# A change to a kernel

A Trainium2 kernel in Tile. Each change is traced through the code before it is run; then its result is given, and at the end why.

## The inputs

From the reference program:

~~~python
kernel_name = 'mk_conv_preact_d4_conv_nchw128_4a3cc7'
~~~

The reference program's inputs, by name, type and shape:

~~~text
x: float32 [8, 128, 64, 64]
L0_conv_conv_w: float32 [64, 64, 3, 3]
L0_conv_conv_b: float32 [64]
L0_conv_expand_w: float32 [64, 128]
L0_conv_concat_w: float32 [128, 64]
L0_conv_concat_b: float32 [64]
L0_conv_ln_g: float32 [64]
L0_conv_ln_b: float32 [64]
L0_conv_in_w: float32 [64, 256]
L0_conv_in_b: float32 [256]
L0_conv_conv1d_w: float32 [3, 128]
L0_conv_conv1d_b: float32 [128]
L0_conv_xproj_w: float32 [128, 36]
L0_conv_dt_w: float32 [4, 128]
L0_conv_dt_b: float32 [128]
L0_conv_A_log: float32 [128, 16]
L0_conv_D_ssm: float32 [128]
L0_conv_out_w: float32 [128, 64]
L0_conv_out_b: float32 [64]
L1_conv_w_down: float32 [128, 128, 9]
L1_conv_w_up: float32 [128, 128, 9]
L1_conv_w_right: float32 [128, 128, 9]
L1_conv_w_left: float32 [128, 128, 9]
L2_conv_w1: float32 [128, 128, 5, 1]
L2_conv_w3: float32 [128, 1, 3, 1]
L2_conv_w4: float32 [128, 3, 1, 8]
L3_conv_offset_w: float32 [27, 128, 3, 3]
L3_conv_offset_b: float32 [27]
L3_conv_dcn_w: float32 [128, 128, 3, 3]
L3_conv_dcn_b: float32 [128]
L3_conv_gamma: float32 [128]
L3_conv_beta: float32 [128]
~~~

## The kernel

This version passes the check below. Parts that the changes do not touch are left out, as marked.

~~~python
from contextlib import ExitStack
import numpy as np
import concourse.bass as bass
import concourse.tile as tile
from concourse import mybir
from concourse._compat import with_exitstack
from concourse.masks import make_identity
F32 = mybir.dt.float32
I32 = mybir.dt.int32
AF = mybir.ActivationFunctionType
ALU = mybir.AluOpType
PSUM = bass.MemoryType.PSUM
DRAM = bass.MemoryType.DRAM
P = 128
B, C, H, W = 8, 128, 64, 64
HW = H * W
NB2 = B // 2
GC, D, DI, N, R, KC = 64, 64, 128, 16, 4, 3
T = 512
TR = T // W
NCH = HW // T
READY = 16 * (NB2 * HW // (2 * T)) + 26
GOT = 6
KK = 9
SIDE = H + 3
DEEP = H + 4
NT = HW // P
@with_exitstack
def conv_preact_kernel(ctx: ExitStack, tc: tile.TileContext, a: dict, out: bass.AP):
# ... lines 30 to 32 left out
    const = ctx.enter_context(tc.tile_pool(name="const", bufs=1))
    dram = ctx.enter_context(tc.tile_pool(name="dram", bufs=1, space=DRAM))
    ident = const.tile([P, P], F32, name="ident")
    make_identity(nc, ident)
    gmat = const.tile([P, P], F32, name="gmat")
# ... lines 38 to 47 left out
    eps = const.tile([P, 1], F32, name="eps")
    nc.gpsimd.memset(eps, 1e-5)
    x1d = [dram.tile([C, HW], F32, name=f"x1d{b}") for b in range(B)]
    x2d = [dram.tile([C, HW], F32, name=f"x2d{b}") for b in range(B)]
    od = [dram.tile([C, HW], F32, name=f"od{b}") for b in range(B)]
    x3d = [dram.tile([C, HW], F32, name=f"x3d{b}") for b in range(B)]
    cd = [dram.tile([P, T], F32, name=f"cd{c}") for c in range(B * HW // (4 * T))]
    tables = [dram.tile([SIDE * DEEP, 2 * C], F32, name=f"table{b}") for b in range(B)]
    norm1 = const.tile([P, B, 2], F32, name="norm1")
    norm2 = {}
    with tc.tile_pool(name="x", bufs=1) as xp, tc.tile_pool(name="l1w", bufs=1) as wd, tc.tile_pool(
        name="l1ps", bufs=1, space=PSUM
    ) as pl:
        X = xp.tile([P, HW, NB2], F32, name="X")
# ... lines 62 to 73 left out
        st = const.tile([P, B * NCH, 6], F32, name="bn_st")
        with tc.tile_pool(name="l2w", bufs=1) as wp, tc.tile_pool(name="l2", bufs=2) as w2, tc.tile_pool(
            name="l3", bufs=2
        ) as w3, tc.tile_pool(name="l2ps", bufs=2, space=PSUM) as p2, tc.tile_pool(
            name="l3ps", bufs=3, space=PSUM
        ) as p3, tc.manual_schedule():
            st2 = [const.tile([P, NCH, 6], F32, name=f"st2_{b}") for b in range(B)]
            one = propagate(tc, a, wd, pl, X)
            next(one)
            for part in exchange(tc, w3, x1d, x2d, norm1, X, st2):
                if part >= 1:
                    next(one)
                    next(one)
            two = Layer2(tc, a, ident, gmat, eps, x2d, x3d, tables, norm2, wp, w2, p2)
            three = Layer3(tc, a, ident, tables, od, st, wp, w3, p3)
            def norm_of(b):
                n = group_norm(tc, w2, p2, gmat, eps, st2[b], "l2a")
                keep = const.tile([P, 2], F32, name=f"norm2_{b}")
                for i in range(2):
                    nc.vector.tensor_copy(keep[:, i : i + 1], n[i])
                norm2[b] = keep[:, 0:1], keep[:, 1:2]
            for b in range(NB2):
                norm_of(b)
            late = residual(tc, w3, x1d, x2d, X, st2, norm_of)
            plans = {}
            for b in range(B):
                for when, what in sorted(two.plan(b).items()):
                    n = b * two.TICKS + when
                    if b == NB2:
                        n = (b + 1) * two.TICKS - (two.TICKS - 5 - when) // 2
                    plans.setdefault(n, []).extend(what)
            last = NB2 * two.TICKS + 30
            for n in range(min(plans), (B + 1) * two.TICKS):
                b, i = n // two.TICKS - 1, n % two.TICKS
                if b >= 0:
                    three.tick(b, i, two.done[b], 2 if n < last else 0)
                for f in plans.pop(n, ()):
                    f()
# ... lines 112 to 114 left out
                elif n < last:
                    if n % 3:
                        next(one, None)
                else:
                    if n == last:
                        run(one)
                        three.bank = pl
                    if n < last + 12 or n % 3 == 0:
                        if next(late, True) and not three.more:
                            size = 3 * 4 * C
                            flat = X.rearrange("p h b -> p (h b)")
                            for i in range(HW * NB2 // size):
                                piece = flat[:, i * size : (i + 1) * size]
                                three.more.append(piece.rearrange("p (k q c) -> p k q c", k=3, c=C))
# ... lines 129 to 133 left out
def borders(tc, X, tables):
    nc = tc.nc
    zero = X[0:DEEP, HW - C // NB2 :, :].rearrange("p h b -> p (h b)")
    nc.vector.memset(zero, 0.0)
    for b in range(B):
# ... lines 139 to 148 left out
def layer0(tc, a, ident, gmat, x_in, x1d, cd, norm1, X, pl):
    nc = tc.nc
    CH = 2 * T
    CR = CH // W
    NCK = HW // CH
    with ExitStack() as ctx:
        wp = ctx.enter_context(tc.tile_pool(name="l0w", bufs=1))
        temps = ExitStack()
        tp = temps.enter_context(tc.tile_pool(name="l0t", bufs=1))
        pu = ctx.enter_context(tc.tile_pool(name="l0u", bufs=1, space=PSUM))
        py = ctx.enter_context(tc.tile_pool(name="l0y", bufs=1, space=PSUM))
        pg = ctx.enter_context(tc.tile_pool(name="l0g", bufs=2, space=PSUM))
        def load(name, shape, *parts, pool=wp):
            t = pool.tile(shape, F32, name=name)
            for sl, src in parts:
                nc.sync.dma_start(t[sl], src)
            return t
        early_x = X.rearrange("p h b -> p (h b)")[:, 0:HW]
        for i in range(4):
            part = slice(i * HW // 4, (i + 1) * HW // 4)
            nc.sync.dma_start(early_x[:, part], x_in[0][:, part])
        ALL, LO, HI = slice(0, P), slice(0, 64), slice(64, P)
        both = lambda src: ((LO, src), (HI, src))
# ... lines 172 to 191 left out
        a_neg = wp.tile([P, 8, 2], F32, name="a_neg")
# ... lines 193 to 196 left out
        with tc.manual_schedule():
            nc.vector.tensor_add(out_b, out_b, concat_b)
            eps = wp.tile([P, 1], F32, name="eps0")
            nc.gpsimd.memset(eps, 1e-5)
            def ps_g(name):
                return pg.tile([P, T], F32, tag="g", name=name)
            avg = wp.tile([P, P], F32, name="avg")
            xa = wp.tile([P, CR + 2, W], F32, name="xa")
# ... lines 205 to 209 left out
            ec = wp.tile([D, D], F32, name="ec")
            nc.vector.tensor_copy(ec, ps[LO, 0:D])
            row = wp.tile([D, 1], F32, name="row")
            nc.vector.reduce_sum(row, ec, axis=mybir.AxisListType.X)
            nc.vector.tensor_scalar_mul(row, row, -1.0 / D)
            ecc = wp.tile([D, D], F32, name="ecc")
# ... lines 216 to 218 left out
            cbc = wp.tile([P, 1], F32, name="cbc")
# ... lines 220 to 227 left out
            w_k = wp.tile([P, KC, DI], F32, name="w_k")
# ... lines 229 to 231 left out
            b_xc = wp.tile([DI, KC], F32, name="b_xc")
# ... lines 233 to 238 left out
            w_dt = wp.tile([DI, DI], F32, name="w_dt")
            nc.vector.tensor_copy(w_dt, ps[:, 0:DI])
            w_bc = wp.tile([DI, 4, 32], F32, name="w_bc")
# ... lines 242 to 247 left out
            n_of = tp.tile([P, 32], F32, name="n_of")
# ... lines 249 to 251 left out
            m_bc = wp.tile([P, 16, 8], F32, name="m_bc")
            nc.vector.tensor_copy(m_bc, n_of[:, 0:8].unsqueeze(1).to_broadcast([P, 16, 8]))
            m_bc = m_bc.rearrange("p d n -> p (d n)")
            m_y = wp.tile([P, 2, 32], F32, name="m_y")
# ... lines 256 to 265 left out
            w2 = ctx.enter_context(tc.tile_pool(name="l0", bufs=2))
            def norm_at(when, st, gm, rs, name):
                box = {}
                def gather():
                    mv = box["mv"] = w2.tile([P, 2], F32, name=f"mv_{name}")
                    nc.vector.bn_aggr(mv, st().rearrange("p a s -> p (a s)"))
                def mean():
                    mv = box["mv"]
                    ps = ps_g("ps_gn")
                    nc.tensor.matmul(ps[:, 0:1], lhsT=gmat, rhs=mv[:, 0:1], start=True, stop=True)
                    nc.vector.tensor_copy(gm, ps[:, 0:1])
                    dm = box["dm"] = w2.tile([P, 3], F32, name=f"{name}_dm")
                    nc.vector.tensor_sub(dm[:, 0:1], mv[:, 0:1], gm)
                    nc.vector.scalar_tensor_tensor(
                        dm[:, 1:2], dm[:, 0:1], dm[:, 0:1], mv[:, 1:2], ALU.mult, ALU.add
                    )
                def variance():
                    dm = box["dm"]
                    ps = ps_g("ps_gv")
                    nc.tensor.matmul(ps[:, 0:1], lhsT=gmat, rhs=dm[:, 1:2], start=True, stop=True)
                    nc.vector.tensor_copy(dm[:, 2:3], ps[:, 0:1])
                    variances.append((dm[:, 2:3], rs))
                for i, f in enumerate((gather, mean, variance)):
                    at(when + i, f)
            def negate():
                nc.scalar.activation(a_neg, a_neg, AF.Exp)
                nc.vector.tensor_scalar_mul(a_neg, a_neg, -1.0)
            total = B * NCK
            norm0 = {}
            S = {}
            events, first = {}, {}
            variances = []
            def logs(halves):
                for e, ln in halves:
                    nc.scalar.activation(ln, e, AF.Ln, bias=1.0)
                for v, _ in variances:
                    nc.scalar.activation(v, v, AF.Ln, bias=eps)
                nc.scalar.preload_act_table_set("exp_and_others")
                for v, rs in variances:
                    nc.scalar.activation(rs, v, AF.Exp, scale=-0.5)
                variances.clear()
            def at(when, what):
                events.setdefault(when, []).append(what)
            def ahead(when, what):
                first.setdefault(when, []).append(what)
            def plan_stats(b, t0, gap):
                st = w2.tile([P, 8, 6], F32, name="st0")
                n0 = norm0.setdefault(b, {})
                own = w2.tile([P, 4], F32, name="norm0", bufs=B)
                def part(i):
                    xs = w2.tile([P, T], F32, name="x_st", bufs=1)
                    nc.sync.dma_start(xs, x_in[b][:, i * T : (i + 1) * T])
                    at_next = lambda: nc.vector.bn_stats(st[:, i, :], xs)
                    return at_next
                n0["gm"], n0["rs"], n0["shift"] = (own[:, i : i + 1] for i in range(3))
                def shift():
                    nc.vector.scalar_tensor_tensor(n0["shift"], n0["gm"], -1.0, n0["rs"], ALU.mult, ALU.mult)
                def scale():
                    for name, w in (("ecc", ecc), ("ec", ec)):
                        own = n0[name] = w2.tile([D, 2, D], F32, name=f"{name}_b")
                        nc.vector.tensor_scalar_mul(own, w.unsqueeze(1).to_broadcast([D, 2, D]), n0["rs"][LO])
                def fold():
                    gm = n0["gm"]
                    for name, bias in (("ecc", cbc), ("ec", out_b)):
                        own = n0[name]
                        ps = ps_g("ps_fold")
                        nc.tensor.matmul(
                            ps[:, 0:1], lhsT=own.rearrange("p i d -> p (i d)"), rhs=gm[LO], start=True, stop=True
                        )
                        n0[name, "b"] = w2.tile([P, 1], F32, name=f"{name}_bias")
                        nc.vector.tensor_sub(n0[name, "b"], bias, ps[:, 0:1])
                def own_part(i):
                    nc.vector.bn_stats(st[:, i, :], early_x[:, i * T : (i + 1) * T])
                for i in range(8):
                    if b == 0:
                        at(t0 + gap * i, lambda i=i: own_part(i))
                        continue
                    box = {}
                    at(t0 + gap * i, lambda i=i, box=box: box.update(f=part(i)))
                    at(t0 + gap * i + gap - 1, lambda box=box: box["f"]())
                norm_at(t0 + 8 * gap, lambda: st, n0["gm"], n0["rs"], "n0")
                at(t0 + 8 * gap + 20, shift)
                at(64 * b - 42, scale)
                at(64 * b - 41, fold)
            def plan_chunk(c):
                b, g = c // NCK, c % NCK
                r0 = g * CR
                t0 = 16 * c
                s = S[c] = {}
                lo, hi = max(0, r0 - 1), min(H, r0 + CR + 1)
                first = lo - (r0 - 1)
                rows = slice(first, first + hi - lo)
                n0 = norm0.setdefault(b, {})
                def load_x():
                    nc.sync.dma_start(
                        xa[LO, 0:CR, :], x_in[b][LO, g * CH : (g + 1) * CH].rearrange("p (r w) -> p r w", w=W)
                    )
                def t_product():
                    n0 = norm0[b]
                    ps = ps_g("ps_t")
                    for h, sl in enumerate((LO, HI)):
                        nc.tensor.matmul(ps[sl, :], lhsT=n0["ecc"][:, 0, :], rhs=xa[LO, 8 * h : 8 * h + 8, :], start=True, stop=True)
                    q = s["q"] = w2.tile([P, KC - 1 + T], F32, name="q")
                    s["sq"] = w2.tile([P, T], F32, name="sq", bufs=1)
                    nc.scalar.activation(s["sq"], ps, AF.Square, bias=n0["ecc", "b"])
                    nc.scalar.activation(q[:, KC - 1 :], ps, AF.Identity, bias=n0["ecc", "b"])
                def t_var():
                    ps = ps_g("ps_var")
                    nc.tensor.matmul(ps, lhsT=avg, rhs=s["sq"], start=True, stop=True)
                    nc.scalar.copy(s["sq"], ps)
                    variances.append((s["sq"], s["sq"]))
                def t_norm():
                    q = s["q"]
                    if g == 0:
                        nc.gpsimd.memset(q[LO, 0 : KC - 1], 0.0)
                    nc.gpsimd.tensor_mul(q[:, KC - 1 :], q[:, KC - 1 :], s["sq"])
                def t_edge():
                    q = s["q"]
                    if g:
                        nc.scalar.copy(q[LO, 0 : KC - 1], S[c - 1]["q"][HI, T:])
                    nc.scalar.copy(q[HI, 0 : KC - 1], q[LO, T:])
                def xs_product():
                    q = s["q"]
                    s["xc"] = w2.tile([DI, 2, T], F32, name="xc", bufs=3)
                    ps = [ps_g("ps_x") for _ in range(2)]
                    for k in range(KC):
                        for h, sl in enumerate((LO, HI)):
                            nc.tensor.matmul(
                                ps[h], lhsT=w_k[sl, k, :], rhs=q[sl, k : k + T], start=(k == 0), stop=(k == KC - 1)
                            )
                    for h in range(2):
                        edge = KC - 1 if g == 0 and h == 0 else 0
                        x = s["xc"][:, h]
                        nc.scalar.activation(x[:, edge:], ps[h][:, edge:], AF.Silu, bias=b_xc[:, 2:3])
                        for i in range(edge):
                            nc.scalar.activation(x[:, i : i + 1], ps[h][:, i : i + 1], AF.Silu, bias=b_xc[:, i : i + 1])
                def z_product():
                    q = s["q"]
                    s["zs"] = w2.tile([DI, 2, T], F32, name="zs")
                    ps = [ps_g("ps_z") for _ in range(2)]
                    for h, sl in enumerate((LO, HI)):
                        nc.tensor.matmul(ps[h], lhsT=in_w[sl, DI:], rhs=q[sl, KC - 1 :], start=True, stop=True)
                    for h in range(2):
                        nc.scalar.activation(s["zs"][:, h], ps[h], AF.Silu, bias=in_b[:, 1:2])
                def v_product(h):
                    if h == 0:
                        for name in ("e", "rv", "w"):
                            s[name] = w2.tile([DI, 2, T], F32, name=name, bufs=1)
                    ps = ps_g("ps_v")
                    nc.tensor.matmul(ps, lhsT=w_dt, rhs=s["xc"][:, h], start=True, stop=True)
                    nc.scalar.activation(s["e"][:, h], ps, AF.Abs, bias=dt_b)
                    nc.scalar.activation(s["rv"][:, h], ps, AF.Relu, bias=dt_b)
                def v_exp():
                    e, w = s["e"], s["w"]
                    nc.scalar.activation(e, e, AF.Exp, scale=-1.0)
                    nc.scalar.activation(w, e, AF.Identity, bias=1.0)
                    nc.scalar.activation(w, w, AF.Identity, bias=1.0, scale=-1.0)
                def v_round():
                    nc.gpsimd.tensor_add(s["w"], s["e"], s["w"])
                def v_log():
                    logs([(s["e"], s["e"])])
                def v_sum(h, part):
                    w = s["w"][:, h]
                    if part == 0:
                        for name in ("dt", "u"):
                            s[name, h] = w2.tile([DI, T], F32, name=name)
                        nc.gpsimd.tensor_add(w, w, s["e"][:, h])
                        nc.gpsimd.tensor_add(s["dt", h], w, s["rv"][:, h])
                    else:
                        nc.gpsimd.tensor_mul(s["u", h], s["dt", h], s["xc"][:, h])
                def bc_product(h):
                    ps = ps_g("ps_bc")
                    nc.tensor.matmul(ps, lhsT=w_bc, rhs=s["xc"][:, h], start=True, stop=True)
                    s["bc", h] = w2.tile([P, T], F32, name="bc", bufs=1)
                    nc.scalar.copy(s["bc", h], ps)
                def spread(h, j, to):
                    rows = slice(32 * j, 32 * j + 32)
                    nc.tensor.matmul(to, lhsT=m_bc[rows], rhs=s["bc", h][rows], start=True, stop=True)
                def c_spread(h):
                    s["C", h] = w2.tile([P, 2, T], F32, name="C")
                    ps = [ps_g("ps_C") for _ in range(2)]
                    for k in range(2):
                        spread(h, k, ps[k])
                    for k in range(2):
                        nc.scalar.copy(s["C", h][:, k], ps[k])
                def b_spread(h):
                    s["B", h] = pu.tile([P, 2, T], F32, name="B_ps")
                    for k in range(2):
                        spread(h, 2 + k, s["B", h][:, k])
                def y_gate(h):
                    y = s["y", h] = s["xc"][:, h]
                    nc.vector.scalar_tensor_tensor(y, y, d_ssm, s["ps_y", h], ALU.mult, ALU.add)
                def y_mul(h):
                    y = s["y", h]
                    nc.gpsimd.tensor_mul(y, y, s["zs"][:, h])
                def load_again():
                    s["xr"] = w2.tile([P, CR + 2, W], F32, name="xr", bufs=1)
                    nc.sync.dma_start(s["xr"][:, rows, :], x_in[b].rearrange("p (r w) -> p r w", w=W)[:, lo:hi, :])
                def normalize():
                    n0 = norm0[b]
                    nc.scalar.activation(
                        xa[HI, rows, :], s["xr"][HI, rows, :], AF.Identity, bias=n0["shift"][HI], scale=n0["rs"][HI]
                    )
                taps = [4] + [k for k in range(9) if k != 4]
                def conv_taps(ks, r0=r0, own=s):
                    if 4 in ks:
                        own["ps_c"] = ps_g("ps_c") if own is s else pl.tile([P, T], F32, tag="ps_l1", name="ps_e")
                    for k in ks:
                        dy, dx = k // 3 - 1, k % 3 - 1
                        for h, sl in enumerate((HI, LO)):
                            q0 = r0 + 8 * h
                            o0, o1 = max(0, -(q0 + dy)), min(TR, H - q0 - dy)
                            c0, c1 = max(0, -dx), min(W, W - dx)
                            nc.tensor.matmul(
                                own["ps_c"].rearrange("p (r w) -> p r w", w=W)[sl, o0:o1, c0:c1],
                                lhsT=conv[HI, k, :],
                                rhs=xa[HI, 1 + 8 * h + o0 + dy : 1 + 8 * h + o1 + dy, c0 + dx : c1 + dx],
                                start=(k == 4), stop=(k == taps[-1]),
                            )
                    if taps[-1] in ks and own is s:
                        for h, sl in enumerate((HI, LO)):
                            nc.scalar.activation(
                                s["res"][HI, h], s["ps_c"][sl], AF.Relu, bias=conv_b[sl]
                            )
                def y_product():
                    n0 = norm0[b]
                    s["res"] = w2.tile([P, 2, T], F32, name="res", bufs=1)
                    ps = ps_g("ps_o")
                    x = s["xr"][LO, 1 : 1 + CR, :].rearrange("p (h r) w -> p h (r w)", h=2)
                    for h, sl in enumerate((LO, HI)):
                        nc.tensor.matmul(ps[sl], lhsT=n0["ec"][:, 0, :], rhs=x[:, h], start=True, stop=False)
                    for h, sl in enumerate((LO, HI)):
                        nc.tensor.matmul(ps[sl], lhsT=out_w, rhs=s["y", h], start=False, stop=True)
                    for h, sl in enumerate((LO, HI)):
                        nc.scalar.activation(s["res"][LO, h], ps[sl], AF.Relu, bias=n0["ec", "b"][sl])
                def out_add():
                    res = s["res"]
                    xr = s["xr"][:, 1 : 1 + CR, :].rearrange("p r w -> p (r w)")
                    res = res.rearrange("p h t -> p (h t)")
                    nc.gpsimd.tensor_add(res, res, xr)
                def keep_x():
                    nc.scalar.copy(X[:, g * CH : (g + 1) * CH, b], s["res"].rearrange("p h t -> p (h t)"))
                def norm_x(part):
                    if part == 0:
                        n0["shift1"] = w2.tile([P, 1], F32, name="shift1")
                        nc.vector.scalar_tensor_tensor(
                            n0["shift1"], norm1[:, b, 0:1], -1.0, norm1[:, b, 1:2], ALU.mult, ALU.mult
                        )
                    v = X[:, part * CH : (part + 1) * CH, b]
                    nc.scalar.activation(v, v, AF.Identity, bias=n0["shift1"], scale=norm1[:, b, 1:2])
                early = {}
                eb = b + NB2
                def early_load():
                    nc.sync.dma_start(
                        xa[HI, rows, :], x_in[eb].rearrange("p (r w) -> p r w", w=W)[HI, lo:hi, :]
                    )
                def early_norm():
                    v, n1 = xa[HI, rows, :], norm0[eb]
                    nc.scalar.activation(v, v, AF.Identity, bias=n1["shift"][HI], scale=n1["rs"][HI])
                def early_relu():
                    early["out"] = w2.tile([P, T], F32, tag="bc", name="early", bufs=1)
                    nc.scalar.activation(early["out"], early["ps_c"], AF.Relu, bias=conv_b)
                def early_store():
                    nc.sync.dma_start(cd[c], early["out"])
                def conv_load():
                    for h, sl in enumerate((HI, LO)):
                        nc.sync.dma_start(s["res"][HI, h], cd[c - total // 2][sl])
                def out_store():
                    nc.sync.dma_start(x1d[b][:, g * CH : (g + 1) * CH], s["res"].rearrange("p h t -> p (h t)"))
                def out_stats():
                    if g == 0:
                        s["st"] = w2.tile([P, 8, 6], F32, name="st1")
                    else:
                        s["st"] = S[c - 1]["st"]
                    for h in range(2):
                        nc.vector.bn_stats(s["st"][:, 2 * g + h, :], s["res"][:, h])
                def also(f, *args):
                    return lambda: f(*args)
                def exps():
                    nc.scalar.preload_act_table_set("exp_and_others")
                beside = c > total // 2
                s["z"] = z_product
                at(t0 - 40, load_x)
                at(t0 - 31 + beside, t_product)
                at(t0 - 30 + beside, t_var)
                if c == 0:
                    at(t0 - 45, also(logs, []))
                    at(t0 - 29, also(logs, []))
                at(t0 - 27, t_norm)
                at(t0 - 25, t_edge)
                if beside:
                    at(t0 - 22, S[c - 1]["z"])
                    ahead(t0 - 21, xs_product)
                    ahead(t0 - 21, exps)
                else:
                    at(t0 - 21, xs_product)
                    if c:
                        at(t0 - 21, S[c - 1]["z"])
                    at(t0 - 21, exps)
                if c == total - 1:
                    at(t0 - 5, z_product)
                    at(t0 - 5, exps)
                for h in range(2):
                    at(t0 - 18 + (2 if beside else 1) * h, also(v_product, h))
                    for part in range(2):
                        at(t0 - 10 + 6 * h + part, also(v_sum, h, part))
                    at(t0 - 3 - beside + 8 * h, also(bc_product, h))
                    at(t0 - 1 + 8 * h, also(c_spread, h))
                    (ahead if beside else at)(t0 + (0 if beside else -1) + 8 * h, also(b_spread, h))
                    at(t0 + 11 + 8 * h, also(y_gate, h))
                at(t0 + 14, also(y_mul, 0))
                at(t0 + 20, also(y_mul, 1))
                at(t0 - 16, v_exp)
                at(t0 - 14, v_round)
                at(t0 - 12, v_log)
                at(t0 + 14, load_again)
                at(t0 + 22, y_product)
                if b < NB2:
                    at(t0 + 20, normalize)
                    for j in range(3):
                        at(t0 + 24 + j, also(conv_taps, taps[3 * j : 3 * j + 3]))
                    at(t0 + 27, early_load)
                    at(t0 + 30, early_norm)
                    for j, ks in enumerate((taps[0:3], taps[3:5], taps[5:7], taps[7:9])):
                        at(t0 + 31 + j, also(conv_taps, ks, r0, early))
                    at(t0 + 34, early_relu)
                    at(t0 + 35, early_store)
                else:
                    at(t0 + 22, conv_load)
                at(t0 + 27, out_add)
                at(t0 + 29, out_store)
                at(t0 + 29, out_stats)
                if b < NB2:
                    at(t0 + 30, keep_x)
                if g == NCK - 1:
                    norm_at(t0 + 32, lambda: s["st"], norm1[:, b, 0:1], norm1[:, b, 1:2], "n1")
                    if b < NB2:
                        for part in range(4):
                            at(t0 + 38 + part, also(norm_x, part))
            def where(i):
                return i // 16, i // 8 % 2, i % 8
            steps = {}
            def step_spread(i, name):
                c, h, q = where(i)
                d0 = where_d(q)
                to = w2.tile([P, T], F32, name=f"{name}_s", bufs=3)
                steps.setdefault(i, {})[name] = to
                nc.sync.dma_start(to, S[c][name, h][d0 : d0 + 16].unsqueeze(1).to_broadcast([16, 8, T]))
            def step_decay(i):
                c, h, q = where(i)
                da = steps[i]["da"] = w2.tile([P, 2, T], F32, name="da", bufs=3)
                for k in range(2):
                    nc.scalar.activation(da[:, k], steps[i]["dt"], AF.Exp, scale=a_neg[:, q, k : k + 1])
            def step_scan(i):
                c, h, q = where(i)
                s, st = S[c], steps[i]
                if q == 0:
                    s["carry", h] = w2.tile([P, 8, 2], F32, name="carry")
                ub = pu.tile([P, 2, T], F32, name="ub_ps")
                nc.vector.tensor_mul(ub, st["u"].unsqueeze(1).to_broadcast([P, 2, T]), s["B", h])
                hb = st["hb"] = w2.tile([P, 2, T], F32, name="hb", bufs=7)
                for k in (0, 1):
                    if h:
                        start = s["carry", 0][:, q, k : k + 1]
                    elif c % NCK:
                        start = S[c - 1]["carry", 1][:, q, k : k + 1]
                    else:
                        start = 0.0
                    nc.vector.tensor_tensor_scan(hb[:, k, :], st["da"][:, k, :], ub[:, k, :], start, ALU.mult, ALU.add)
            def step_weigh(i):
                c, h, q = where(i)
                hb = steps[i]["hb"]
                nc.gpsimd.tensor_copy(S[c]["carry", h][:, q, :], hb[:, :, T - 1])
                nc.gpsimd.tensor_mul(hb, hb, S[c]["C", h])
            def round_sum(i):
                c, h, q = where(i)
                if q == 0:
                    S[c]["ps_y", h] = py.tile([DI, T], F32, name="ps_y")
                for k in range(2):
                    for j in range(4):
                        nc.tensor.matmul(
                            S[c]["ps_y", h][32 * j : 32 * j + 32, :],
                            lhsT=m_y[:, q // 4, :],
                            rhs=steps[i + j]["hb"][:, k, :],
                            start=(q == 0 and k == 0), stop=(q == 4 and k == 1),
                        )
            n_steps = 16 * total
            for c in range(total):
                plan_chunk(c)
                if c % NCK == 0:
                    b = c // NCK
                    if b == 0:
                        plan_stats(b, -72, 1)
                        at(-42, negate)
                    else:
                        plan_stats(b, 64 * b - 92 if b < NB2 else 64 * (b - NB2) - 26, 4)
            for i in range(min(events), n_steps + 60):
                for what in first.pop(i, ()):
                    what()
                if 0 <= i - 1 < n_steps:
                    step_weigh(i - 1)
                if 0 <= i + 2 < n_steps:
                    step_decay(i + 2)
                if 0 <= i < n_steps:
                    step_scan(i)
                if 0 <= i + 3 < n_steps:
                    step_spread(i + 3, "u")
                if 0 <= i + 5 < n_steps:
                    step_spread(i + 5, "dt")
                if i % 4 == 1 and 0 <= i - 5 < n_steps:
                    round_sum(i - 5)
                for what in events.pop(i, ()):
                    what()
                yield i
            logs([])
def run(thread):
    for _ in thread:
        pass
def exchange(tc, pool, x1d, x2d, norm1, X, st2):
    nc = tc.nc
    shift = pool.tile([P, NB2], F32, name="shift", bufs=1)
    for i in range(NB2):
        gm, rs = norm1[:, NB2 + i, 0:1], norm1[:, NB2 + i, 1:2]
        nc.vector.scalar_tensor_tensor(shift[:, i : i + 1], gm, -1.0, rs, ALU.mult, ALU.mult)
    def load(queue, b0, g):
        pair = pool.tile([P, 3, T], F32, tag="got", name="pair", bufs=GOT)
        for i in range(2):
            queue.dma_start(pair[:, i], x1d[b0 + i][:, g * T : (g + 1) * T])
        return pair
    ahead = [load(nc.sync, b0, 0) for b0 in (0, 2)]
    for g in range(NCH):
        s = slice(g * T, (g + 1) * T)
        new = [load(nc.scalar, b0, g) for b0 in (4, 6)]
        old, ahead = ahead, []
        for b in range(NB2):
            x = old[b // 2][:, b % 2]
            (nc.vector if b % 2 else nc.gpsimd).tensor_add(x, x, X[:, s, b])
        if g + 1 < NCH:
            ahead = [load(nc.sync, b0, g + 1) for b0 in (0, 2)]
        for b in range(NB2):
            x = old[b // 2][:, b % 2]
            nc.sync.dma_start(x2d[b][:, s], x)
            nc.vector.bn_stats(st2[b][:, g, :], x)
        for i in range(NB2):
            rs = norm1[:, NB2 + i, 1:2]
            nc.scalar.activation(X[:, s, i], new[i // 2][:, i % 2], AF.Identity, bias=shift[:, i : i + 1], scale=rs)
        yield g
def residual(tc, pool, x1d, x2d, X, st2, norm_of):
    nc = tc.nc
    tiles = {}
    def load(n):
        b, g = NB2 + n // NCH, n % NCH
        tiles[n] = pool.tile([P, T], F32, name="res")
        nc.sync.dma_start(tiles[n], x1d[b][:, g * T : (g + 1) * T])
    def add(n):
        b, g = NB2 + n // NCH, n % NCH
        s = slice(g * T, (g + 1) * T)
        nc.vector.tensor_add(tiles[n], tiles[n], X[:, s, b - NB2])
        nc.vector.bn_stats(st2[b][:, g, :], tiles[n])
    def store(n):
        b, g = NB2 + n // NCH, n % NCH
        nc.sync.dma_start(x2d[b][:, g * T : (g + 1) * T], tiles[n])
        if g == NCH - 1:
            norm_of(b)
    total = NB2 * NCH
    for n in range(total + 2):
        if 0 <= n - 2 < total:
            store(n - 2)
        if n < total:
            load(n)
        if 0 <= n - 1 < total:
            add(n - 1)
        yield
def propagate(tc, a, wp, psum, X):
    nc = tc.nc
    K, PAD = 9, 4
    names = ("w_down", "w_up", "w_right", "w_left")
    for i, name in enumerate(names):
        w = wp.tile([P, K, P], F32, name="w_dir")
        nc.sync.dma_start(w, a[name])
        yield
        v = X.rearrange("p (h w) b -> p h w b" if i < 2 else "p (h w) b -> p w h b", w=W)
        reverse = i % 2
        for s in range(1, H):
            cur = H - 1 - s if reverse else s
            prev = cur + 1 if reverse else cur - 1
            ps = psum.tile([P, W, NB2], F32, tag="ps_l1", name="ps_l1")
            for k in [PAD] + [k for k in range(K) if k != PAD]:
# ... lines 754 to 763 left out
def group_norm(tc, pool, psum, gmat, eps, st, tag):
    nc = tc.nc
    mv = pool.tile([P, 2], F32, name="gn_mv")
    nc.vector.bn_aggr(mv, st.rearrange("p a s -> p (a s)"))
    ps = psum.tile([P, T], F32, tag=tag, name="gn_ps")
    nc.tensor.matmul(ps[:, 0:1], lhsT=gmat, rhs=mv[:, 0:1], start=True, stop=True)
    n = pool.tile([P, 4], F32, name="gn", bufs=4)
    gm, rs, shift, dm = (n[:, i : i + 1] for i in range(4))
    nc.vector.tensor_copy(gm, ps[:, 0:1])
    nc.vector.tensor_sub(dm, mv[:, 0:1], gm)
# ... lines 774 to 776 left out
    nc.vector.reciprocal(rs, rs)
    nc.vector.scalar_tensor_tensor(shift, gm, -1.0, rs, ALU.mult, ALU.mult)
    return rs, shift
class Layer2:
    TICKS = 96
    def __init__(self, tc, a, ident, gmat, eps, x2d, x3d, tables, norm2, wp, w2, pp):
# ... lines 783 to 786 left out
        self.w1 = wp.tile([P, 5, P], F32, name="w1")
        nc.sync.dma_start(self.w1, a["w1"])
        self.w3 = wp.tile([P, 3], F32, name="w3")
        nc.sync.dma_start(self.w3, a["w3"])
        w4s = wp.tile([P, 3, 8], F32, name="w4s")
        nc.sync.dma_start(w4s, a["w4"])
        self.w4 = wp.tile([P, 3, P], F32, name="w4")
# ... lines 794 to 798 left out
        self.offw = wp.tile([P, KK, 32], F32, name="offw")
        nc.vector.memset(self.offw, 0.0)
        nc.sync.dma_start(self.offw[:, :, 0 : 3 * KK], a["offset_w"])
        self.offb = wp.tile([P, 1], F32, name="offb")
# ... lines 803 to 805 left out
        base_i = w2.tile([P, NT, 3, 3, 2], I32, tag="fi", name="base_i", bufs=1)
# ... lines 807 to 816 left out
        self.base = wp.tile([P, NT, 2 * KK], F32, name="base")
        nc.vector.tensor_copy(self.base, base_i.rearrange("p t i j c -> p t (i j c)"))
        self.x3h = wp.tile([P, H // 2 + 2, W], F32, name="x3h")
        nc.vector.memset(self.x3h, 0.0)
        edge = wp.tile([P, 1], F32, name="edge")
        nc.vector.tensor_add(edge, ident[:, W - 1 : W], ident[:, P - 1 : P])
        self.inside = wp.tile([P, 1], F32, name="inside")
        nc.vector.tensor_scalar(self.inside, edge, -1.0, 1.0, ALU.mult, ALU.add)
        self.done = {}
    def plan(self, b):
        nc, w2, pp = self.nc, self.w2, self.pp
        events = {}
        def at(when, f, *args):
            events.setdefault(when, []).append(lambda: f(*args))
        rows = lambda ap: ap.rearrange("p (r w) -> p r w", w=W)
        x2_rows, x3_rows = rows(self.x2d[b]), rows(self.x3d[b])
        S = {}
        def x2_load(g):
            lo, hi = max(0, g * TR - 1), min(H, g * TR + TR + 3)
            S["x2", g] = w2.tile([P, TR + 4, W], F32, name="x2")
            at_ = lo - (g * TR - 1)
            nc.sync.dma_start(S["x2", g][:, at_ : at_ + hi - lo, :], x2_rows[:, lo:hi, :])
            S["in", g] = lo, hi, at_
        def x2_norm(g):
            rs, shift = self.norm2[b]
            lo, hi, at_ = S["in", g]
            S["xn", g] = w2.tile([P, TR + 4, W], F32, name="xn2", bufs=1)
            sl = slice(at_, at_ + hi - lo)
            nc.scalar.activation(S["xn", g][:, sl, :], S["x2", g][:, sl, :], AF.Identity, bias=shift, scale=rs)
        def t1_product(g):
            r0 = g * TR
            first, last = (r0 + 1 if g else 0), min(H, r0 + TR + 1)
            t1 = S["t1", g] = w2.tile([P, TR + 2, W], F32, name="t1")
            if g == 0:
                nc.vector.memset(t1[:, 0, :], 0.0)
            else:
                nc.scalar.copy(t1[:, 0:2, :], S["t1", g - 1][:, TR : TR + 2, :])
            if last < r0 + TR + 1:
                nc.vector.memset(t1[:, TR + 1, :], 0.0)
            for a0, a1 in ([(0, 1)] if g == 0 else []) + [(r0 + 1, last)]:
                ps = pp.tile([P, TR, W], F32, tag="l2a", name="ps_t1")
# ... lines 858 to 870 left out
        def t4_product(g):
            ps = S["t4", g] = pp.tile([P, TR, W], F32, tag="l2b", name="ps_t4", bufs=1)
            for k in (1, 0, 2):
                dx = 2 * (k - 1)
                c0, c1 = max(0, -dx), min(W, W - dx)
                nc.tensor.matmul(
                    ps[:, :, c0:c1],
                    lhsT=self.w4[:, k, :],
                    rhs=S["xn", g][:, 1 : 1 + TR, c0 + dx : c1 + dx],
                    start=(k == 1),
                    stop=(k == 2),
                )
        def t3_start(g):
            acc = S["acc", g] = pp.tile([P, TR, W], F32, tag="l2a", name="ps_t3")
            nc.scalar.activation(acc, S["t1", g][:, 0:TR, :], AF.Identity, scale=self.w3[:, 0:1])
        def t3_gate(g):
            acc, t1, t4 = S["acc", g], S["t1", g], S["t4", g]
            nc.vector.scalar_tensor_tensor(acc, t1[:, 1 : 1 + TR, :], self.w3[:, 1:2], acc, ALU.mult, ALU.add)
            t3 = w2.tile([P, TR, W], F32, name="t3")
            nc.vector.scalar_tensor_tensor(t3, t1[:, 2 : 2 + TR, :], self.w3[:, 2:3], acc, ALU.mult, ALU.add)
            nc.vector.tensor_mul(t4, t3, t4)
            nc.vector.tensor_add(t3, S["x2", g][:, 1 : 1 + TR, :], t4)
            S["x3", g] = t3.rearrange("p r w -> p (r w)")
            nc.sync.dma_start(self.x3d[b][:, g * T : (g + 1) * T], S["x3", g])
        def x3_stats(g):
            if g == 0:
                S["st"] = w2.tile([P, NCH, 6], F32, name="st3")
            nc.vector.bn_stats(S["st"][:, g, :], S["x3", g])
        def x3_norm_stats():
            S["n3"] = group_norm(self.tc, w2, pp, self.gmat, self.eps, S["st"], "l2a")
        HR = H // 2
        def x3_load(u):
            r0 = u * HR
            lo, hi = max(0, r0 - 1), min(H, r0 + HR + 1)
            S["x3h"] = self.x3h
            S["at"] = slice(lo - (r0 - 1), hi - (r0 - 1))
            nc.sync.dma_start(S["x3h"][:, S["at"], :], x3_rows[:, lo:hi, :])
        def x3_norm():
            rs, shift = S["n3"]
            v = S["x3h"][:, S["at"], :]
            nc.scalar.activation(v, v, AF.Identity, bias=shift, scale=rs)
        def tokens(u, g, slot):
            tab = self.tables[b].rearrange("(x y) (s c) -> x y s c", y=DEEP, c=C)
            x3 = S["x3h"].rearrange("p r w -> p (r w)")
            ps = pp.tile([P, 4, P], F32, tag="l2a", name="ps_tok")
# ... lines 916 to 918 left out
            if slot == 0:
                S["tok"] = w2.tile([P, 4, 2, C], F32, name="tok")
# ... lines 921 to 932 left out
        def offsets(ks, u):
            if 4 in ks:
                S["off"] = pp.tile([P, TR, W], F32, tag="l2b", name="ps_off", bufs=1)
# ... lines 936 to 949 left out
        def offsets_out(u):
            omc = w2.tile([P, T], F32, name="omc", bufs=1)
            nc.scalar.activation(omc, S["off"].rearrange("p r w -> p (r w)"), AF.Identity, bias=self.offb)
            ps = pp.tile([P, 4, 4, 32], F32, tag="l2a", name="ps_om")
# ... lines 954 to 957 left out
            if u == 0:
                S["om"] = w2.tile([P, NT, 3 * KK], F32, name="om", bufs=1)
# ... lines 960 to 962 left out
        def yx(ap):
            v = ap.rearrange("p t (k c) -> p t k c", c=2)
            return v[:, :, :, 0], v[:, :, :, 1]
        def tile18(name):
            return w2.tile([P, NT, 2 * KK], F32, name=name, bufs=1)
        def positions():
            pos = S["pos"] = S["om"][:, :, 0 : 2 * KK]
            nc.vector.tensor_add(pos, pos, self.base)
            nc.vector.tensor_scalar(pos, pos, -2.0, float(H), ALU.max, ALU.min)
            S["mask"] = S["om"][:, :, 2 * KK :]
            nc.scalar.activation(S["mask"], S["mask"], AF.Sigmoid)
        def floors():
            fi = w2.tile([P, NT, 2 * KK], I32, name="fi", bufs=1)
            nc.vector.tensor_copy(fi, S["pos"])
            fl = S["fl"] = tile18("fl")
            nc.vector.tensor_copy(fl, fi)
            up = S["up"] = tile18("up")
            nc.vector.tensor_tensor(up, fl, S["pos"], ALU.is_gt)
            nc.vector.tensor_sub(fl, fl, up)
        def fractions():
            nc.vector.tensor_sub(S["pos"], S["pos"], S["fl"])
            nc.vector.tensor_scalar(S["up"], S["pos"], -1.0, 1.0, ALU.mult, ALU.add)
            S["wgt"] = w2.tile([P, NT, KK, 4], F32, name="wgt")
            S["idx"] = w2.tile([P, NT, KK], I32, name="idx")
            fy, fx = yx(S["fl"])
            lin = S["lin"] = w2.tile([P, NT, KK], F32, name="lin", bufs=1)
            nc.vector.scalar_tensor_tensor(lin, fx, float(DEEP), fy, ALU.mult, ALU.add)
            nc.vector.tensor_scalar_add(S["idx"], lin, float(2 * DEEP + 2))
        def weights(dy):
            lo, hi = S["up"], S["pos"]
            nc.vector.tensor_mul(S["lin"], S["mask"], yx((lo, hi)[dy])[0])
            for dx, w in enumerate((lo, hi)):
                nc.vector.tensor_mul(S["wgt"][:, :, :, 2 * dy + dx], S["lin"], yx(w)[1])
            if dy:
                self.done[b] = S["idx"], S["wgt"]
# ... lines 998 to 1025 left out
class Layer3:
    PAIR, G3, WT = 2, 3, 16
    def __init__(self, tc, a, ident, tables, od, st, wp, w2, pp):
        nc = self.nc = tc.nc
        self.ident, self.tables, self.od, self.st = ident, tables, od, st
        self.w2, self.pp = w2, pp
        self.dcn_w = wp.tile([P, KK, P], F32, name="dcn_w")
        nc.sync.dma_start(self.dcn_w, a["dcn_w"])
        self.dcn_b = wp.tile([P, 1], F32, name="dcn_b")
        nc.sync.dma_start(self.dcn_b, a["dcn_b"])
        self.bank = self.wps = None
        self.more, self.turns = [], 0
        self.late = {}
        self.n = 0
    def later(self, ticks, f, *args):
        self.late.setdefault(self.n + ticks, []).append(lambda: f(*args))
    def fetch(self, b, t, k0, idx):
# ... lines 1043 to 1045 left out
        if at_ < GOT:
            got = self.w2.tile([P, G3, 4, C], F32, name="got", bufs=GOT)
        else:
            got = self.more[at_ - GOT]
        for k in range(G3):
# ... lines 1051 to 1057 left out
    def weigh(self, b, t, k0, wgt, got, sums):
        nc, G3 = self.nc, self.G3
        if k0 == 0 and t % self.WT == 0:
            self.wps = None
            if self.bank is not None:
                self.wps = self.bank.tile([P, self.WT, KK, 3], F32, tag="ps_l1", name="wps")
                nc.scalar.copy(self.wps, wgt[:, t : t + self.WT, :, 0:3])
        if k0 == 0 and t % self.PAIR == 0:
            self.samp = self.w2.tile([P, KK, self.PAIR * P], F32, name="samp")
        w = wgt[:, t, k0 : k0 + G3, 0:3] if self.wps is None else self.wps[:, t % self.WT, k0 : k0 + G3, :]
        nc.vector.tensor_mul(
            got[:, :, 0:3, :], got[:, :, 0:3, :], w.unsqueeze(3).to_broadcast([P, G3, 3, C])
# ... lines 1070 to 1075 left out
        self.later(2, self.turn, got, sums, self.samp, k0, t % self.PAIR * P)
        if k0 + G3 == KK and t % self.PAIR == self.PAIR - 1:
            self.later(4, self.convolve, b, t + 1 - self.PAIR, self.samp)
    def sum(self, got, sums):
        for n in range(sums):
            q = 2 - n
            self.nc.vector.tensor_add(got[:, :, 0:q, :], got[:, :, 0:q, :], got[:, :, q : 2 * q, :])
    def turn(self, got, sums, samp, k0, col):
        nc, parts = self.nc, 4 >> sums
        ps = self.pp.tile([P, self.G3, P], F32, name="ps_s")
        for k in range(self.G3):
            for q in range(parts):
                nc.tensor.matmul(
                    ps[:, k, :], lhsT=got[:, k, q, :], rhs=self.ident, is_transpose=True,
                    start=(q == 0), stop=(q == parts - 1),
                )
        self.later(1, self.keep, ps, samp, k0, col)
    def keep(self, ps, samp, k0, col):
        self.nc.scalar.copy(samp[:, k0 : k0 + self.G3, col : col + P], ps)
    def convolve(self, b, t0, samp):
        nc, N2 = self.nc, self.PAIR * P
        ps = self.pp.tile([P, N2], F32, name="ps_o", bufs=1)
        for k in range(KK):
            nc.tensor.matmul(
                ps, lhsT=self.dcn_w[:, k, :], rhs=samp[:, k, :], start=(k == 0), stop=(k == KK - 1)
            )
        self.later(1, self.bias, b, t0, ps)
    def bias(self, b, t0, ps):
        N2 = self.PAIR * P
        if t0 % 4 == 0:
            self.out = self.w2.tile([P, T], F32, name="o_out")
        o = self.out[:, t0 % 4 * P : t0 % 4 * P + N2]
        self.nc.scalar.activation(o, ps, AF.Identity, bias=self.dcn_b)
        if t0 % 4:
            self.later(1, self.store, b, t0 // 4, self.out)
    def store(self, b, g, out):
        self.nc.sync.dma_start(self.od[b][:, g * T : (g + 1) * T], out)
        self.nc.vector.bn_stats(self.st[:, b * NCH + g, :], out)
    def tick(self, b=None, i=0, data=None, sums=1):
        if b is not None:
            t, k0 = i // 3, i % 3 * self.G3
            got = self.fetch(b, t, k0, data[0])
        for f in self.late.pop(self.n, ()):
            f()
        if b is not None:
            self.weigh(b, t, k0, data[1], got, sums)
        self.n += 1
def finish(tc, a, eps, od, x3d, y_out, st, wp):
    nc = tc.nc
    E = 2 * T
    gamma = wp.tile([P, 1], F32, name="gamma")
    nc.sync.dma_start(gamma, a["gamma"])
    beta = wp.tile([P, 1], F32, name="beta")
    nc.sync.dma_start(beta, a["beta"])
    mv = wp.tile([P, 2], F32, name="bn_mv")
    nc.vector.bn_aggr(mv, st.rearrange("p a s -> p (a s)"))
    sc = wp.tile([P, 1], F32, name="bn_sc")
# ... lines 1133 to 1135 left out
    with tc.tile_pool(name="l3e", bufs=4) as ep:
        for b in range(B):
            for g in range(HW // E):
                s = slice(g * E, (g + 1) * E)
                x3 = ep.tile([P, E], F32, name="x3")
                nc.sync.dma_start(x3, x3d[b][:, s])
                v = ep.tile([P, E], F32, name="o_in")
# ... lines 1143 to 1186 left out
def kernel(**inputs):
# ... lines 1188 to 1191 left out
    for name, v in layouts({k: np.asarray(v) for k, v in inputs.items()}).items():
        v = np.ascontiguousarray(v)
        arrays[f"in_{name}"] = v
        args[name] = nc.dram_tensor(f"in_{name}", v.shape, mybir.dt.from_np(v.dtype), kind="ExternalInput").ap()
    out = nc.dram_tensor("out", (B, C, H, W), F32, kind="ExternalOutput").ap()
# ... lines 1197 to 1200 left out
~~~

## The check

Each version is built for the chip and then run in the instruction-level simulator with its race detector on. The run must end, and the outputs must be finite and agree with the reference within bounds. A version can fail by a data race, a semaphore race, a deadlock, NaN or inf, wrong values, a read of memory that it has not written, or a refusal by the build. The simulator fills memory that was never written with NaN and refuses most reads of bytes that still belong to an earlier tile. Tile gives a tile its slot at its first write; tiles of one tag take their slots in the order in which the code first writes them, while other ready work may be reordered; a deadlock over slots is found when the kernel is built. The race detector takes semaphore waits and drains, with what follows from them, as order. Queue order serves between TensorE's matmuls and transposes, except in the row-tile case below; on another engine it does not order a compute instruction's write after an earlier compute instruction's read, whatever the distance. It also counts as data races, when nothing orders them, two engines on one PSUM bank and 32-partition quadrant, reads included; two matmuls from different row tiles of one tiling mode into one bank and quadrant; and two Pool instructions in which different Q7 cores both read or both write the same 16 partitions, the cores being counted from each operand's start partition. A wait on an engine's compute instruction covers its earlier compute instructions. Most reads of SBUF or PSUM bytes last written under another tensor's name are refused, padding included.

## Change 1, to the kernel above

~~~diff
--- before.py
+++ after.py
@@ -344,7 +344,7 @@
                     at(t0 + gap * i, lambda i=i, box=box: box.update(f=part(i)))
                     at(t0 + gap * i + gap - 1, lambda box=box: box["f"]())
                 norm_at(t0 + 8 * gap, lambda: st, n0["gm"], n0["rs"], "n0")
-                at(t0 + 8 * gap + 20, shift)
+                at(t0 + 8 * gap + (20 if gap != 3 else 5), shift)
                 at(64 * b - 42, scale)
                 at(64 * b - 41, fold)
             def plan_chunk(c):
@@ -550,6 +550,7 @@
                 at(t0 - 30 + beside, t_var)
                 if c == 0:
                     at(t0 - 45, also(logs, []))
+                if c <= 1:
                     at(t0 - 29, also(logs, []))
                 at(t0 - 27, t_norm)
                 at(t0 - 25, t_edge)
@@ -568,16 +569,17 @@
                 for h in range(2):
                     at(t0 - 18 + (2 if beside else 1) * h, also(v_product, h))
                     for part in range(2):
-                        at(t0 - 10 + 6 * h + part, also(v_sum, h, part))
-                    at(t0 - 3 - beside + 8 * h, also(bc_product, h))
-                    at(t0 - 1 + 8 * h, also(c_spread, h))
-                    (ahead if beside else at)(t0 + (0 if beside else -1) + 8 * h, also(b_spread, h))
+                        at(t0 - (14 if c == h == 0 else 10) + 6 * h + part, also(v_sum, h, part))
+                    lead = 12 if c == h == 0 else 0
+                    at(t0 - 3 - beside + 8 * h - lead, also(bc_product, h))
+                    at(t0 - 1 + 8 * h - lead, also(c_spread, h))
+                    (ahead if beside else at)(t0 + (0 if beside else -1) + 8 * h - lead, also(b_spread, h))
                     at(t0 + 11 + 8 * h, also(y_gate, h))
                 at(t0 + 14, also(y_mul, 0))
                 at(t0 + 20, also(y_mul, 1))
                 at(t0 - 16, v_exp)
-                at(t0 - 14, v_round)
-                at(t0 - 12, v_log)
+                at(t0 - (14 if c else 16), v_round)
+                at(t0 - (12 if c else 15), v_log)
                 at(t0 + 14, load_again)
                 at(t0 + 22, y_product)
                 if b < NB2:
@@ -658,7 +660,9 @@
                         plan_stats(b, -72, 1)
                         at(-42, negate)
                     else:
-                        plan_stats(b, 64 * b - 92 if b < NB2 else 64 * (b - NB2) - 26, 4)
+                        near = b % NB2 < 2 and b != NB2 + 1
+                        start = 64 * b - 92 if b < NB2 else 64 * (b - NB2) - 26
+                        plan_stats(b, (-8 if b < NB2 else -7) if near else start, 3 if near else 4)
             for i in range(min(events), n_steps + 60):
                 for what in first.pop(i, ()):
                     what()
~~~

### Trace

1. The hunks in order.
   - `shift` of `plan_stats` moves from offset 20 to 5 when `gap == 3`. It touches `own` ("norm0").
   - `logs([])` at t0-29 now runs for c = 0 and c = 1. It touches the list `variances` and the tile "sq".
   - For c = 0, h = 0, `v_sum` moves 4 ticks earlier, and `bc_product`, `c_spread` and `b_spread` move 12 earlier. Tags: dt, u, bc, C, g, B_ps.
   - For c = 0, `v_round` moves from -14 to -16 and `v_log` from -12 to -15. They touch e, w and `variances`.
   - `plan_stats` for b = 1 starts at -8 and for b = 4 at -7, both with gap 3 (formerly -28 and -26, gap 4). Tags: x_st, st0, mv_n0, n0_dm, norm0, g.

2. Who is "near"? `b % NB2 < 2 and b != NB2 + 1`, in the branch for b > 0, gives 1 and 4. b = 5 is excluded and keeps 64-26 = 38. b = 0 keeps (-72, 1), so its shift stays at -72+8+20 = -44. Only b = 1 and b = 4 use gap 3.

3. Do the rescaled variances meet a `logs` before `shift`? `norm_at(t0 + 8 * gap)` puts b = 1 at 16, 17, 18 and b = 4 at 17, 18, 19; the third entry appends to `variances`. `v_log` of c = 1 is at 4 and of c = 2 at 32-12 = 20. So the call at 20 writes both `rs`. Shifts are at -8+24+5 = 21 and -7+24+5 = 22. Both read `gm` (17, 18) and `rs` (20) after their writes.

4. Are later readers of these norms served? For b = 1, scale is at 22 and fold at 23; `t_product` of c = 4 is at 64-31 = 33. For b = 4, the first reader is `early_norm` of c = 0 at 30, which takes `shift` (22) and `rs` (20). Its scale stays at 214. Every read follows its write in the code.

5. Are the eight statistics complete at gather? b = 1 loads at -8, -5, ..., 13 and runs `bn_stats` two ticks later, -6, ..., 15; gather is at 16. b = 4 loads at -7, ..., 14, with statistics at -5, ..., 16 and gather at 17. All eight slices of `st` are written first.

6. Does "x_st", with `bufs=1`, lock up? First writes alternate: b1 at -8, b4 at -7, b1 at -5, b4 at -4. The b4 load at -7 needs the b1 read at -6, and the b1 load at -5 stands before the b4 read in the same tick's list. So sync is blocked until a VectorE instruction that the code writes later. The question is whether VectorE can in turn need a DMA behind the blocked one.
   - First trip: at -6 VectorE needs only the load of -8.
   - Middle trip: the b4 load at 11 waits for the b1 `bn_stats` at 12. `step_scan(12)` precedes it and needs `u` of step 12, issued at 9, and `dt` of step 12, issued at 7, whose decay is on ScalarE at 10. All precede the load. `y_gate(0)` at 11 needs `round_sum` from 9.
   - Last trip: the b4 load at 14 waits for the read at 15, after `step_scan(15)`, whose `u` was issued at 12.
   - The b1 loads wait for a b4 read in the same tick; nothing between them in the list feeds VectorE.

   No cycle closes. The former schedule had the same crossing (loads -28, -26, read -25), though without scans between for its early trips; the scan dependencies above are what settle the new one.

7. "st0" has two slots: b0 releases its slot at gather -64, b1 writes first at -6, b4 at -5. The next are b2 at 39 and b5 at 41, after gathers at 16 and 17. "mv_n0" and "n0_dm" hold b1 and b4 together, exactly two; the last use of dm is the logs at 20, and the next n0 norm starts near 68. No slot is short.

8. The "g" banks, two slots. The means and variances now fall at 17 to 19. Is a "g" tile held over those ticks? `ps_c` of c = 0 opens at 24, and `c_spread` of c = 1 opens and evacuates at 15 and 23. None is held, and each ps_gn or ps_gv is copied out in its own event.

9. The c = 0 chain after the move: `v_product` at -18 and -17; at -16 `v_exp`, then `v_round` because it is appended later; `v_log` at -15; `v_sum(0, 0)` at -14 and `(0, 1)` at -13. `w = e + w` reads e after the exponential and before the in-place logarithm, as required; the logarithm comes after in the code, so the tracked write-after-read waits for Pool. `v_sum(0, 0)` then reads the logarithm. For h = 1 the parts stay at -4 and -3, before `v_product` of c = 1 reuses e and rv at -2 and `v_exp` reuses w at 0.

10. Does moving `v_log` strand the variance of c = 1? `t_var` of c = 1 is at 16-30 = -14, now after the call at -15. Its `t_norm` at -11 would see a bare variance. The new `logs` for c = 1 runs at 16-29 = -13, between them. That closes it. For c = 2, `t_var` is at 2, `v_log` of c = 1 at 4 and `t_norm` at 5. "sq" of c = 1 is first written at -15, after the c = 0 read at -27.

11. Spreads of c = 0, h = 0: `bc_product` at -15 reads `xc` from -21. `c_spread` and `b_spread` at -13 read "bc". "bc" has one slot; its next write is h = 1 at 5, after those readers. "C" has two slots: -13 and 7. "B_ps" has one: -13, read by scans 0 to 7, and next written in the events of tick 7, after `step_scan(7)`. At -13 the two C tiles use both "g" slots and are copied out in the same event. The matmuls use row tiles 0 and 1 in separate banks, and row tiles 2 and 3 in the two banks of B_ps, so no two row tiles write one bank together. Next tenants of those banks wait for a reader.

12. Consumers of dt and u: the spread of dt for step 0 is at -5 and of u at -3, after -14 and -13. Both tags have two slots: c0h0, c0h1, then c1h0 at 6, past the last dt read at 2 and, for u written at 7, past its last read at 4.

13. No new operand, shape or tile appears, so legality and space do not change. Pool instructions on all 128 partitions keep the same start partition, so the cores match. The omitted weight preparation is untouched.

14. Ranking: no fault was found. The riskiest accesses are `t_norm` of c = 1, closed by the `logs` at -13, and the early shift of b = 4, closed by the `v_log` of c = 2 at 20. The crossed loads on the single "x_st" slot remain acyclic. A pass is forecast.

Verdict before the run: it passes the check (chance of passing: 90 in 100).

### Result

The version passed the check. It also gave the right result on a Trainium2 chip.

## Why change 1 passed

A near version read memory that it had not written, or went out of bounds:

~~~text
RuntimeError: Attempt to read data for sbuf tensor norm0_285 (id: 54) accessed memory that's potentially conflicting with
  - xproj_w_164 (line 162, id: 14)
~~~

From that version to this one:

~~~diff
--- before.py
+++ after.py
@@ -345,5 +345,5 @@
                     at(t0 + gap * i + gap - 1, lambda box=box: box["f"]())
                 norm_at(t0 + 8 * gap, lambda: st, n0["gm"], n0["rs"], "n0")
-                at(t0 + 8 * gap + 20, shift)
+                at(t0 + 8 * gap + (20 if gap != 3 else 5), shift)
                 at(64 * b - 42, scale)
                 at(64 * b - 41, fold)
~~~

The risky place is the `shift` column of the group norm for b = 4. With the new start -7 and gap 3, mean runs at 18, variance at 19, and the `v_log` of c = 2 writes `rs` at 20. The first reader of that column is `early_norm` of c = 0, at t0+30 = 30, through `bias=n1["shift"][HI]`. The line `at(t0 + 8 * gap + (20 if gap != 3 else 5), shift)` puts the write at -7+24+5 = 22: after `rs`, before the reader.

The near version keeps offset 20, so b = 4 writes `shift` at -7+24+20 = 37, seven ticks after `early_norm`. The tile `norm0` then holds `gm` and `rs`, but its third column still has older bytes. The message names a read of `norm0_285` that conflicts with `xproj_w_164`; that this tile is the one of b = 4 is likely, since b = 1 would get its shift at 36 and `normalize` of c = 4 reads it only at 84.

In the kernel before the change, gap 4 gave -26+32+20 = 26, also before 30, which protected it. The write and read ticks come from the code; that bytes last written under another tensor's name are refused comes from the check, and the message shows it.

The trace in hindsight. The forecast was right. Step 4 decided it, with step 3: `shift` at 22 follows `rs` at 20 and precedes `early_norm` at 30. Step 2 rightly confines gap 3 to b = 1 and b = 4. Step 6, on the crossed loads of the single "x_st" slot, was the most open doubt; the build and run settle that no deadlock arises. The result also settles steps 10 and 11 for this version. Step 13 sets aside omitted weight preparation without relying on its contents.

To carry over. When a producer chain is moved or its spacing changed in a tick schedule, recompute every fixed offset tied to it and compare each write with its earliest reader. That reader may belong to another batch's plan, as `early_norm` of c = 0 reads the norm of b = 4.
